# A change to a kernel

A Trainium2 kernel in raw Bass. Each change is traced through the code before it is run; then its result is given, and at the end why.

## The inputs

From the reference program:

~~~python
kernel_name = 'mk_flamingo_gated_d1_seqx_r4_47a221'
~~~

The reference program's inputs, by name, type and shape:

~~~text
x: float32 [8, 512, 256]
ctx_1024: float32 [8, 512, 256]
mask_Bx1x1xS2_ff0: float32 [8, 1, 1, 512]
g_xattn: float32 [1]
g_ffn: float32 [1]
L0_xattn_cq_w: float32 [256, 256]
L0_xattn_cq_b: float32 [256]
L0_xattn_ck_w: float32 [256, 256]
L0_xattn_ck_b: float32 [256]
L0_xattn_cv_w: float32 [256, 256]
L0_xattn_cv_b: float32 [256]
L0_xattn_co_w: float32 [256, 256]
L0_xattn_co_b: float32 [256]
L0_xattn_co_g: float32 [256]
L0_xattn_co_be: float32 [256]
L0_xattn_sq_w: float32 [256, 256]
L0_xattn_sq_b: float32 [256]
L0_xattn_sk_w: float32 [256, 256]
L0_xattn_sk_b: float32 [256]
L0_xattn_sv_w: float32 [256, 256]
L0_xattn_sv_b: float32 [256]
L0_xattn_so_w: float32 [256, 256]
L0_xattn_so_b: float32 [256]
L0_xattn_so_g: float32 [256]
L0_xattn_so_be: float32 [256]
L0_xattn_fi_w: float32 [256, 1024]
L0_xattn_fi_b: float32 [1024]
L0_xattn_fo_w: float32 [1024, 256]
L0_xattn_fo_b: float32 [256]
L0_xattn_fo_g: float32 [256]
L0_xattn_fo_be: float32 [256]
L0_ffn_rms_weight: float32 [256]
L0_ffn_gate_w: float32 [8, 256]
L0_ffn_w1: float32 [8, 896, 256]
L0_ffn_w2: float32 [8, 256, 896]
L0_ffn_w3: float32 [8, 896, 256]
~~~

## The kernel

This version passes the check below. Parts that the changes do not touch are left out, as marked.

~~~python
import concourse.bass as bass
from concourse import mybir
from contextlib import ExitStack
F32 = mybir.dt.float32
F32R = mybir.dt.float32r
BF16 = mybir.dt.bfloat16
U32 = mybir.dt.uint32
I32 = mybir.dt.int32
ALU = mybir.AluOpType
ACT = mybir.ActivationFunctionType
AX = mybir.AxisListType
P = 128
B, S, D = 8, 512, 256
H, DH = 16, 16
F = 1024
I = 896
NE = 8
QT = S // P
KD = D // P
KF = F // P
# ... lines 21 to 23 left out
HALF = P // 2
# ... lines 25 to 28 left out
GT = 3
GR = GT * P
T = B * S
STEPS = (2 * T + NE * (GR - 1)) // GR
STEPS += STEPS % 2
CAP = T + GR
ROW_MASK, ROW_MAX = 3 * DH, 3 * DH + 2
def split_products(hi_l, lo_l, hi_r, lo_r):
    return [(hi_l, hi_r), (hi_l, lo_r), (lo_l, hi_r)]
def mixer_phase(nc, ctx, A, scratch):
    sb = lambda name, shape, dt=F32: ctx.enter_context(nc.sbuf_tensor(name, shape, dt))
    sem_list = []
    def sem(name):
        s = ctx.enter_context(nc.semaphore(name))
        sem_list.append(s)
        return s
    ident, topv, slots, tanh_g = A["ident"], A["topv"], A["slots"], A["tanh_g"]
    experts, running = A["experts"], A["running"]
    w_hi = sb("w_hi", [P, 8, KD, D], F32R)
    w_lo = sb("w_lo", [P, 8, KD, D], F32R)
    fi_hi = sb("fi_hi", [P, KD, F], F32R)
    fi_lo = sb("fi_lo", [P, KD, F], F32R)
    fo_hi = sb("fo_hi", [P, KF, D], F32R)
    fo_lo = sb("fo_lo", [P, KF, D], F32R)
    gate_hi = sb("gate_hi", [P, KD, NE], F32R)
    gate_lo = sb("gate_lo", [P, KD, NE], F32R)
    rows = {n: sb("row_" + n, [P, D]) for n in ROW_NAMES}
# ... lines 56 to 62 stand in the diff
    fi_col = lambda mt: cols[:, 4 * KD + mt:4 * KD + mt + 1]
    with nc.sbuf_tensor("w_raw", [P, 8, KD, D], F32) as w_raw, \
            nc.sbuf_tensor("fi_raw", [P, KD, F], F32) as fi_raw, \
            nc.sbuf_tensor("fo_raw", [P, KF, D], F32) as fo_raw, \
            nc.sbuf_tensor("gate_raw", [P, KD, NE], F32) as gate_raw, \
            nc.sbuf_tensor("g_raw", [P, 2], F32) as g_raw, \
            nc.semaphore("weights_in") as weights_in, \
            nc.semaphore("hi_made") as hi_made, \
            nc.semaphore("lo_made") as lo_made, \
            nc.semaphore("ident_zero") as ident_zero, \
            nc.semaphore("ident_made") as ident_made, \
            nc.semaphore("iota_made") as iota_made, \
            nc.semaphore("tanh_made") as tanh_made, \
            nc.Block() as block:
        raws = [(w_raw[:, j], w_hi[:, j], w_lo[:, j]) for j in range(8)]
        raws += [(fi_raw[:, :, :], fi_hi[:, :, :], fi_lo[:, :, :]),
                 (fo_raw[:, :, :], fo_hi[:, :, :], fo_lo[:, :, :]),
                 (gate_raw[:, :, :], gate_hi[:, :, :], gate_lo[:, :, :])]
        @block.sync
        def _(sp):
            sp.dma_start(w_raw[:, :, :, :], A["attn_w"]).then_inc(weights_in, 16)
            sp.dma_start(fi_raw[:, :, :], A["fi_w"]).then_inc(weights_in, 16)
            sp.dma_start(fo_raw[:, :, :], A["fo_w"]).then_inc(weights_in, 16)
            sp.dma_start(gate_raw[:, :, :], A["gate_w"]).then_inc(weights_in, 16)
            sp.dma_start(cols[:, :], A["cols"]).then_inc(weights_in, 16)
            for n in ROW_NAMES:
                sp.dma_start(rows[n][:, :], A[n].partition_broadcast(P)).then_inc(weights_in, 16)
            sp.dma_start(g_raw[:, 0:1], A["g_xattn"].partition_broadcast(P)).then_inc(weights_in, 16)
            sp.dma_start(g_raw[:, 1:2], A["g_ffn"].partition_broadcast(P)).then_inc(weights_in, 16)
        n_loads = 5 + len(ROW_NAMES) + 2
        @block.scalar
        def _(act):
            act.wait_ge(weights_in, 16 * n_loads)
            act.activation(tanh_g[:, :], g_raw[:, :], ACT.Tanh).then_inc(tanh_made, 1)
# ... lines 97 to 107 left out
        def _(pool):
# ... lines 109 to 120 left out
            pool.tensor_scalar(first_row[:, :], experts[:, :], float(CAP), 0.0, ALU.mult, ALU.add)
# ... lines 122 to 127 left out
    in_lo = work[:, KF * S:2 * KF * S].rearrange("p (m n) -> p m n", m=KF)
    a_hi = sb("a_hi", [P, KD, S], F32R)
    a_lo = sb("a_lo", [P, KD, S], F32R)
    c_hi = sb("c_hi", [P, KD, S], F32R)
    c_lo = sb("c_lo", [P, KD, S], F32R)
    x_tok = sb("x_tok", [P, QT, D])
    n_tok = sb("n_tok", [P, QT, D])
    h_tok = sb("h_tok", [P, QT, D])
    vaug = sb("vaug", [P, QT, H, 2 * DH])
    probs = sb("probs", [P, 4, 2, S])
    ev = sb("ev", [P, NG, S])
    nmf = ev[0:G, NG - 1]
    negmax = sb("negmax", [P, NG, QT, G])
    nm_hi = sb("nm_hi", [G, S], F32R)
    nm_lo = sb("nm_lo", [G, S], F32R)
    words = lambda ap: ap.bitcast(F32)
    mask_row, mask_hi, mask_lo = ev[0:1, NG - 1], nm_hi[0:1, :], nm_lo[0:1, :]
    ones_row = kz[ROW_MAX:ROW_MAX + 1, 0, 0, :]
    zero_row = kz[HALF:HALF + 1, 0, 0, :]
    stats = sb("stats", [P, QT, 6])
    mv = sb("mv", [P, QT, 2])
    var_eps = sb("var_eps", [P, QT])
    rstd = sb("rstd", [P, QT])
    sumsq = sb("sumsq", [P, QT])
    rden = sb("rden", [P, QT, H])
# ... lines 153 to 164 stand in the diff
    with nc.semaphore("cleared") as cleared, nc.semaphore("ones_placed") as ones_placed, \
            nc.Block() as block:
        @block.vector
        def _(dve):
            dve.memset(kz[:, :, :, :].bitcast(F32), 0.0).then_inc(cleared, 1)
            dve.memset(work[:, :].bitcast(F32), 0.0).then_inc(cleared, 1)
            dve.memset(vaug[:, :, :, :], 0.0).then_inc(cleared, 1)
            dve.memset(ones_r.bitcast(F32), 1.0).then_inc(cleared, 1)
            dve.wait_ge(cleared, 3)
            dve.memset(vaug[:, :, :, DH:DH + 1], 1.0)
        @block.sync
        def _(sp):
            sp.wait_ge(cleared, 4)
            for half in range(2):
                for t in range(2):
                    sp.dma_start(words(kz[HALF * half + ROW_MAX + t:HALF * half + ROW_MAX + t + 1, :, half, :]),
                                 words(ones_r).unsqueeze(1).to_broadcast([1, NP_, S])).then_inc(ones_placed, 16)
            sp.wait_ge(ones_placed, 64)
    scattered = ctx.enter_context(nc.semaphore("scattered"))
    x_in = sem("x_in")
    ctx_in = sem("ctx_in")
    mask_in = sem("mask_in")
    mask_made = sem("mask_made")
    var_made = sem("var_made")
    rstd_made = sem("rstd_made")
# ... lines 190 to 230 left out
    slots_made = sem("slots_made")
# ... lines 232 to 236 left out
    with nc.Fori(0, B) as b:
        with nc.Block() as block:
            @block.sync
            def _(sp):
                sp.dma_start(h_tok[:, :, :], A["ctx"][b]).then_inc(ctx_in, 16)
                sp.dma_start(x_tok[:, :, :], A["x"][b]).then_inc(x_in, 16)
                sp.dma_start(mask_row, A["mask"][b]).then_inc(mask_in, 16)
                for l in range(2):
# ... lines 245 to 248 left out
                    for half in range(2):
                        for t in range(2):
                            src = ((mask_hi, mask_lo)[t] if l == 0 else zero_row)
                            sp.dma_start(words(kz[HALF * half + ROW_MASK + t:HALF * half + ROW_MASK + t + 1, :, half, :]),
                                         words(src).unsqueeze(1).to_broadcast([1, NP_, S])).then_inc(k_filled, 16)
                        for t in range(4):
                            src = ones_row if t < 2 else zero_row
                            sp.dma_start(words(qst[HALF * half + ROW_MASK + t:HALF * half + ROW_MASK + t + 1, :, :]),
                                         words(src).unsqueeze(1).to_broadcast([1, NP_, S])).then_inc(q_filled, 16)
                    for what in range(2):
                        for mt in range(KD):
# ... lines 260 to 263 left out
                            for i in range(H // KD):
                                pair, half = (H // KD * mt + i) // 2, i % 2
                                for t in range(3):
                                    at = slice(HALF * half + DH * t, HALF * half + DH * t + DH)
                                    dst = qst[at, pair, :] if what else kz[at, pair, half, :]
                                    sp.dma_start(words(dst), words(parts[t][DH * i:DH * i + DH, mt])) \
                                        .then_inc((k_filled, q_filled)[what], 16)
                    for g in range(NG):
                        sp.wait_ge(nm_lo_made, NG * l + g + 1)
                        for j in range(G):
                            for t in range(2):
                                at = HALF * (j % 2) + ROW_MAX + t
                                sp.dma_start(words(qst[at:at + 1, 2 * g + j // 2, :]),
# ... lines 277 to 279 left out
                sp.dma_start(scratch["res"][b], x_tok[:, :, :]).then_inc(stored, 16)
                sp.wait_ge(stored, 16)
            @block.gpsimd
            def _(pool):
                chain = [0]
                def link(ins):
                    chain[0] += 1
                    ins.then_inc(pool_chain, 1)
                    pool.wait_ge(pool_chain, chain[0])
# ... lines 289 to 292 left out
                def add_beta(n, name):
                    for qt in range(QT):
                        pool.wait_ge(affine_mul, QT * n + qt + 1)
                        pool.tensor_tensor(n_tok[:, qt], h_tok[:, qt], rows[name][:, :], ALU.add) \
                            .then_inc(normed, 1)
                def residual(n, name):
                    pool.wait_ge(tr_in, KD * (n + 1))
                    for qt in range(QT):
                        pool.tensor_tensor(n_tok[:, qt], n_tok[:, qt], rows[name][:, :], ALU.add) \
                            .then_inc(res_made, 1)
                pool.wait_ge(mask_in, 16)
                pool.tensor_scalar(mask_row, mask_row, 1.0 / SCALE, 0.0, ALU.mult, ALU.add) \
# ... lines 305 to 333 left out
                pool.wait_ge(slots_made, 1)
                for s in range(2):
                    for qt in range(QT):
                        n = QT * s + qt
                        pool.indirect_dma_start(
                            out=scratch["xs"], in_=n_tok[:, qt], in_offset=None,
                            out_offset=bass.IndirectOffsetOnAxis(ap=slot_now[:, n:n + 1], axis=0)) \
# ... lines 341 to 343 left out
            def _(act):
# ... lines 345 to 354 left out
                for l in range(2):
# ... lines 356 to 374 left out
                    for g in range(NG):
                        for s in range(8):
# ... lines 377 to 380 left out
                            act.activation(probs[:, s % 4], ps[:, 2 * (s % 2):2 * (s % 2) + 2],
# ... lines 382 to 397 left out
                for qt in range(QT):
                    act.wait_ge(normed, 4 * QT + qt + 1)
                    act.activation(ev[:, qt, 0:D], h_tok[:, qt], ACT.Square,
# ... lines 401 to 403 left out
            def _(dve):
                chain = [0]
                def link(ins):
                    chain[0] += 1
                    ins.then_inc(dve_chain, 1)
                    return chain[0]
                def settle():
                    dve.wait_ge(dve_chain, chain[0])
                def statistics(src):
                    for qt in range(QT):
                        link(dve.bn_stats(stats[:, qt], src[:, qt]))
                    settle()
                    for qt in range(QT):
                        link(dve.bn_aggr(mv[:, qt], stats[:, qt]))
                    settle()
                    dve.tensor_scalar(var_eps[:, :], mv[:, :, 1], LN_EPS, None, ALU.add) \
                        .then_inc(var_made, 1)
                def normalise(dst, src, n):
                    dve.wait_ge(rstd_made, n + 1)
                    for qt in range(QT):
                        yield qt, dve.tensor_scalar(dst[:, qt], src[:, qt], mv[:, qt, 0:1],
                                                    rstd[:, qt:qt + 1], ALU.subtract, ALU.mult)
# ... lines 426 to 435 left out
                def close(n, gamma):
                    for qt in range(QT):
                        dve.wait_ge(o_mm, QT * n + qt + 1)
                        dve.wait_ge(res_made, QT * n + qt + 1)
                        dve.tensor_tensor(h_tok[:, qt], ps[:, o_bank(n, qt), 0:D], n_tok[:, qt],
                                          ALU.add).then_inc(h_made, 1)
                    dve.wait_ge(h_made, QT * (n + 1))
                    statistics(h_tok)
                    for qt, ins in normalise(h_tok, h_tok, n + 1):
                        link(ins)
                    settle()
                    for qt in range(QT):
                        dve.tensor_tensor(h_tok[:, qt], h_tok[:, qt], rows[gamma][:, :],
                                          ALU.mult).then_inc(affine_mul, 1)
# ... lines 450 to 455 left out
                for l in range(2):
                    if l == 1:
                        lo_of_in(1, 6)
                    for what in range(2):
                        for mt in range(KD):
                            n = 4 * l + 2 * what + mt
                            dve.wait_ge(qk_hi_made, n + 1)
                            dve.scalar_tensor_tensor(
                                (k_lo, q_lo)[what][:, mt], ps[:, (2, 0)[what] + mt],
                                col_of(l, what, mt), (k_hi, q_hi)[what][:, mt].bitcast(F32),
                                ALU.add, ALU.subtract).then_inc(qk_lo_made, 1)
                    for kt in range(QT):
                        dve.wait_ge(v_mm, QT * l + kt + 1)
                        half = kt % 2
                        dve.tensor_tensor(
                            vaug[:, kt, :, 0:DH],
                            ps[:, V_BANK[kt], 0:D].rearrange("p (h d) -> p h d", d=DH),
                            rows[("cv_b", "sv_b")[l]][:, :].rearrange("p (h d) -> p h d", d=DH),
                            ALU.add).then_inc(v_made, 1)
                    for n in range(16 * NG):
# ... lines 476 to 478 left out
                        dve.tensor_reduce(negmax[:, g, qt, j:j + 1], ps[:, 4 + n % 2], AX.X,
                                          ALU.max, negate=True).then_inc(max_made, 1)
                    for qt in range(QT):
                        dve.wait_ge(at_tr, QT * l + qt + 1)
                        src = ps[:, qt].rearrange("p (h d) -> p h d", d=2 * DH)
                        link(dve.reciprocal(rden[:, qt], src[:, :, DH]))
                        settle()
                        dve.tensor_tensor(h_tok[:, qt].rearrange("p (h d) -> p h d", d=DH),
                                          src[:, :, 0:DH],
                                          rden[:, qt].unsqueeze(2).to_broadcast([P, H, DH]),
                                          ALU.mult).then_inc(at_norm, 1)
# ... lines 490 to 496 left out
                for qt in range(QT):
                    dve.wait_ge(normed, 3 * QT + qt + 1)
                    link(dve.scalar_tensor_tensor(x_tok[:, qt], n_tok[:, qt], tanh_g[:, 0:1],
                                                  x_tok[:, qt], ALU.mult, ALU.add))
                settle()
                statistics(x_tok)
                for qt, ins in normalise(h_tok, x_tok, 4):
                    ins.then_inc(normed, 1)
                dve.wait_ge(normed, 5 * QT)
                for qt in range(QT):
                    dve.scalar_tensor_tensor(x_tok[:, qt], h_tok[:, qt], tanh_g[:, 1:2],
                                             x_tok[:, qt], ALU.mult, ALU.add).then_inc(out_made, 1)
                dve.wait_ge(sq_made, QT)
                dve.tensor_scalar(var_eps[:, :], sumsq[:, :], 1.0 / D, RMS_EPS, ALU.mult,
                                  ALU.add).then_inc(var_made, 1)
                dve.wait_ge(rstd_made, 6)
                for qt in range(QT):
                    dve.scalar_tensor_tensor(n_tok[:, qt], h_tok[:, qt], rstd[:, qt:qt + 1],
                                             rows["rms"][:, :], ALU.mult, ALU.mult) \
                        .then_inc(normed, 1)
                lo_of_in(3, 2)
                dve.wait_ge(lg_mm, 1)
                link(dve.tensor_copy(logits[:, :, :],
                                     ps[:, 4, 0:QT * NE].rearrange("p (q e) -> p q e", q=QT)))
                settle()
                for qt in range(QT):
                    link(dve.max(max8[:, qt], logits[:, qt]))
                settle()
                for qt in range(QT):
# ... lines 526 to 532 stand in the diff
                    link(dve.tensor_tensor(
                        onehot[:, s], experts[:, :].unsqueeze(1).to_broadcast([P, QT, NE]),
                        chosen_f[:, :, s].unsqueeze(2).to_broadcast([P, QT, NE]), ALU.is_equal))
                settle()
                dve.tensor_tensor(picks[:, :, :], onehot[:, 0], onehot[:, 1], ALU.add) \
                    .then_inc(picks_made, 1)
                dve.wait_ge(rank_mm, 1)
                for qt in range(QT):
# ... lines 541 to 562 stand in the diff
                def turn(src, bank, ready, base, done):
                    for mt in range(KD):
                        for qt in range(QT):
                            if mt == 0:
                                pe.wait_ge(ready, base + qt + 1)
                            ins = pe.transpose(ps[:, bank + mt, qt * P:(qt + 1) * P],
                                               src[:, qt, mt * P:(mt + 1) * P], ident[:, :])
                        ins.then_inc(done, 1)
                def product(out, left, right):
                    terms = [(l_, r_) for ls, rs in zip(left, right)
                             for l_, r_ in split_products(*ls, *rs)]
                    for n, (l_, r_) in enumerate(terms):
                        ins = pe.matmul(out, l_, r_, start=n == 0, stop=n == len(terms) - 1)
                    return ins
                pe.wait_ge(ctx_in, 16)
                for mt in range(KD):
                    for qt in range(QT):
                        ins = pe.transpose(ps[:, mt, qt * P:(qt + 1) * P],
                                           h_tok[:, qt, mt * P:(mt + 1) * P], ident[:, :])
                    ins.then_inc(tr_ctx, 1)
                turn(n_tok, 6, normed, 0, tr_in)
                for l in range(2):
                    if l == 0:
                        src_hi, src_lo = c_hi, c_lo
                        pe.wait_ge(c_lo_made, KD)
# ... lines 588 to 603 left out
                    for kt in range(QT):
# ... lines 605 to 607 left out
                        product(ps[:, V_BANK[kt], 0:D],
                                [(src_hi[:, k, c], src_lo[:, k, c]) for k in range(KD)],
                                [(w(V, w_hi, k, slice(0, D)), w(V, w_lo, k, slice(0, D)))
# ... lines 611 to 629 left out
                    def values(g, kt):
# ... lines 631 to 634 left out
                        for j in range(G):
                            half, i = j % 2, j // 2
                            ins = pe.matmul(ps[32 * j:32 * j + 32, 6], vaug[:, kt, G * g + j],
                                            probs[:, (2 * kt + i) % 4, half], start=kt == 0,
# ... lines 639 to 675 left out
                    for qt in range(QT):
                        c = slice(qt * P, (qt + 1) * P)
                        product(ps[:, o_bank(l, qt), 0:D],
                                [(c_hi[:, k, c], c_lo[:, k, c]) for k in range(KD)],
                                [(w(O, w_hi, k, slice(0, D)), w(O, w_lo, k, slice(0, D)))
# ... lines 681 to 690 left out
                for qt in range(QT):
                    c = slice(qt * P, (qt + 1) * P)
                    product(ps[:, o_bank(2, qt), 0:D],
                            [(in_hi[:, k, c], in_lo[:, k, c]) for k in range(KF)],
                            [(fo_hi[:, k], fo_lo[:, k]) for k in range(KF)]).then_inc(o_mm, 1)
                turn(n_tok, 2, normed, 5 * QT, tr_in)
                pe.wait_ge(a_lo_made, 4 * KD)
                for qt in range(QT):
                    c = slice(qt * P, (qt + 1) * P)
                    ins = product(ps[:, 4, qt * NE:(qt + 1) * NE],
                                  [(a_hi[:, k, c], a_lo[:, k, c]) for k in range(KD)],
                                  [(gate_hi[:, k], gate_lo[:, k]) for k in range(KD)])
                ins.then_inc(lg_mm, 1)
                pe.wait_ge(picks_made, 1)
                flat = picks[:, :, :].rearrange("p q e -> p (q e)")
                pe.matmul(ps[:, 5, 0:QT * NE], before[:, :], flat, start=True, stop=True)
                pe.matmul(ps[:, 5, QT * NE:2 * QT * NE], ones_sq[:, :], flat, start=True, stop=True) \
                    .then_inc(rank_mm, 1)
        nc.all_engine_barrier(sems_to_clear=range(sem_list[0].num, sem_list[-1].num + 1))
ROW_NAMES = ["cv_b", "co_b", "co_g", "co_be", "sv_b", "so_b", "so_g", "so_be", "fo_b", "fo_g",
             "fo_be", "rms"]
V_BANK = (4, 5, 6, 7)
def o_bank(n, qt):
    return qt if n < 2 else (6, 7, 0, 1)[qt]
def expert_phase(nc, ctx, A, scratch):
# ... lines 716 to 722 stand in the diff
    with nc.sbuf_tensor("steps_f", [P, STEPS], F32) as steps_f, \
            nc.sbuf_tensor("firsts", [P, NE], F32) as firsts, \
# ... lines 725 to 730 stand in the diff
            nc.Block() as block:
        @block.gpsimd
        def _(pool):
            pool.iota(steps_f[:, :], pattern=[[1, STEPS]], base=0, channel_multiplier=0,
                      allow_small_or_imprecise_dtypes=True).then_inc(iota_s, 1)
        @block.vector
        def _(dve):
            n = [0]
            def step(ins):
                n[0] += 1
                ins.then_inc(chain_sem, 1)
                dve.wait_ge(chain_sem, n[0])
            count = running[:, QT]
            step(dve.tensor_copy(counts_i[:, :], count))
            dve.memset(zeros[:, :, :], 0.0).then_inc(counts_made, 1)
            dve.wait_ge(iota_s, 1)
            over = past[:, :, 0:T // GR + 1]
            j = steps_f[:, 0:T // GR + 1]
            step(dve.tensor_scalar(found[:, 0, 0:T // GR + 1], j, float(GR), None, ALU.mult))
            step(dve.tensor_tensor(over, count.unsqueeze(2).to_broadcast([P, NE, T // GR + 1]),
                                   found[:, 0, 0:T // GR + 1].unsqueeze(1)
                                   .to_broadcast([P, NE, T // GR + 1]), ALU.is_gt))
            step(dve.tensor_reduce(need[:, :], over, AX.X, ALU.add))
            step(dve.tensor_copy(upto[:, 0], need[:, :]))
            for r, reach in enumerate((1, 2, 4)):
                step(dve.tensor_copy(upto[:, r + 1, 0:reach], upto[:, r, 0:reach]))
                step(dve.tensor_tensor(upto[:, r + 1, reach:], upto[:, r, reach:],
                                       upto[:, r, 0:NE - reach], ALU.add))
            step(dve.tensor_tensor(past[:, :, :],
                                   steps_f[:, :].unsqueeze(1).to_broadcast([P, NE, STEPS]),
                                   upto[:, 3].unsqueeze(2).to_broadcast([P, NE, STEPS]), ALU.is_ge))
            by_step = past[:, :, :].rearrange("p e n -> p n e")
            expert, begun, spare, inside, row = (found[:, m] for m in range(5))
            step(dve.tensor_reduce(expert, by_step, AX.X, ALU.add))
            step(dve.tensor_scalar(spare, expert, float(NE), None, ALU.is_ge))
            step(dve.tensor_scalar(expert, expert, float(NE - 1), None, ALU.min))
            step(dve.tensor_tensor(past[:, :, :], past[:, :, :],
                                   need[:, :].unsqueeze(2).to_broadcast([P, NE, STEPS]), ALU.mult))
            step(dve.tensor_reduce(begun, by_step, AX.X, ALU.add))
            step(dve.tensor_tensor(inside, steps_f[:, :], begun, ALU.subtract))
            step(dve.tensor_scalar(found[:, 5], spare, -1.0, 1.0, ALU.mult, ALU.add))
            step(dve.tensor_tensor(inside, inside, found[:, 5], ALU.mult))
            step(dve.tensor_scalar(inside, inside, float(GR), None, ALU.mult))
# ... lines 774 to 783 stand in the diff
            for e in range(NE):
                at = sp.value_load(counts_i[0:1, e:e + 1], min_val=0, max_val=T)
                sp.dma_start(scratch["xs"][bass.ds(at + e * CAP, GR), :]
                             .rearrange("(t p) d -> p t d", p=P), zeros[:, :, :]).then_inc(padded, 16)
            sp.wait_ge(padded, 16 * NE)
    w_raw = sb("we_raw", [P, 3, KD * I])
    w_hi = sb("we_hi", [P, 2, 3, KD * I], F32R)
    w_lo = sb("we_lo", [P, 2, 3, KD * I], F32R)
    x_raw = sb("x_raw", [P, 2, GT, D])
    x_hi = sb("x_hi", [P, 2, KD, GR], F32R)
    x_lo = sb("x_lo", [P, 2, KD, GR], F32R)
    silu = sb("silu", [P, 2, GR])
    u_f = sb("u_f", [P, 2, GR])
    u_hi = sb("u_hi", [P, KI, GR], F32R)
    u_lo = sb("u_lo", [P, KI, GR], F32R)
    eo = sb("eo_sb", [P, GT, D])
    raw_in = [sem(f"raw_in{c}") for c in range(3)]
    x_in = [sem("x_in0"), sem("x_in1")]
    whi_made = sem("whi_made")
    wlo_made = sem("wlo_made")
    xt_mm = sem("xt_mm")
    xhi_made = sem("xhi_made")
    xlo_made = sem("xlo_made")
    up_mm = sem("up_mm")
    silu_made = sem("silu_made")
    u_made = sem("u_made")
# ... lines 810 to 812 left out
    eo_made = sem("eo_made")
    eo_out = sem("eo_out")
    def wait(eng, s, value):
        if not isinstance(value, int) or value > 0:
            eng.wait_ge(s, value)
    def over_steps(eng, body, prologue=None):
        for k in range(2):
            body(0, k, False)
        with eng.Fori(1, STEPS // 2 - 1) as i:
            for k in range(2):
                body(i, k, False)
        for k in range(2):
            body(STEPS // 2 - 1, k, k == 1)
    with nc.Block() as block:
        @block.sync
        def _(sp):
            def body(i, k, last):
                n = i * 2 + k
                e = sp.value_load(table[0:1, 0, bass.ds(n, 1)], min_val=0, max_val=NE - 1)
                r = sp.value_load(table[0:1, 1, bass.ds(n, 1)], min_val=0, max_val=NE * CAP - GR)
                wait(sp, xt_mm, n * 2 - 2)
                sp.dma_start(x_raw[:, k], scratch["xs"][bass.ds(r, GR), :]
                             .rearrange("(t p) d -> p t d", p=P)).then_inc(x_in[k], 16)
                for c in range(3):
                    wait(sp, wlo_made, n * 3 - 2 + c)
                    sp.dma_start(w_raw[:, c], A["experts_w"][bass.ds(e, 1), c]
# ... lines 839 to 841 left out
        def _(dve):
            def split(n, k, c):
                wait(dve, raw_in[c], n * 16 + 16)
                if c == 2:
                    wait(dve, down_kt, n * KI - KI)
                dve.tensor_copy(w_hi[:, k, c], w_raw[:, c]).then_inc(whi_made, 1)
                wait(dve, whi_made, n * 3 + c + 1)
                dve.tensor_tensor(w_lo[:, k, c], w_raw[:, c], w_hi[:, k, c].bitcast(F32),
                                  ALU.subtract).then_inc(wlo_made, 1)
            def lo_of_x(n, k, mt):
                wait(dve, xhi_made, n * 2 + mt + 1)
                dve.tensor_tensor(x_lo[:, k, mt], ps[:, 7, 0:GR], x_hi[:, k, mt].bitcast(F32),
# ... lines 854 to 858 left out
            def body(i, k, last):
                n = i * 2 + k
                for it in range(KI):
                    slot = (k + it) % 2
                    wait(dve, silu_made, n * KI + it + 1)
                    wait(dve, up_mm, n * (2 * KI) + 2 * it + 2)
                    wait(dve, ulo_made, n * KI + it - 1)
                    dve.tensor_tensor(u_f[:, slot], ps[:, 2 * slot + 1, 0:GR], silu[:, slot],
                                      ALU.mult).then_inc(u_made, 1)
                    if last:
                        continue
                    if it % 2 and it < 6:
                        split(n + 1, 1 - k, it // 2)
                    if it in (3, 5):
                        lo_of_x(n + 1, 1 - k, (it - 3) // 2)
            over_steps(dve, body)
        @block.gpsimd
        def _(pool):
            def body(i, k, last):
                n = i * 2 + k
                for it in range(KI):
                    slot = (k + it) % 2
                    wait(pool, uhi_made, n * KI + it + 1)
                    pool.tensor_tensor(u_lo[:, it], u_f[:, slot], u_hi[:, it].bitcast(F32),
                                       ALU.subtract).then_inc(ulo_made, 1)
            over_steps(pool, body)
        @block.scalar
        def _(act):
            def hi_of_x(n, k, mt):
                wait(act, xt_mm, n * 2 + mt + 1)
                act.activation(x_hi[:, k, mt], ps[:, 7, 0:GR], ACT.Copy).then_inc(xhi_made, 1)
            def hi_of_u(n, k, it):
                wait(act, u_made, n * KI + it + 1)
                wait(act, down_kt, n * KI + it + 1 - KI)
                act.activation(u_hi[:, it], u_f[:, (k + it) % 2], ACT.Copy).then_inc(uhi_made, 1)
            def put_out(n):
# ... lines 895 to 904 stand in the diff
            def body(i, k, last):
                n = i * 2 + k
                for it in range(KI):
                    slot = (k + it) % 2
                    wait(act, up_mm, n * (2 * KI) + 2 * it + 1)
                    wait(act, u_made, n * KI + it - 1)
                    act.activation(silu[:, slot], ps[:, 2 * slot, 0:GR], ACT.Silu) \
                        .then_inc(silu_made, 1)
                    if it:
                        hi_of_u(n, k, it - 1)
                    if it == 1 and not (isinstance(n, int) and n == 0):
                        put_out(n - 1)
                    if it in (3, 5) and not last:
                        hi_of_x(n + 1, 1 - k, (it - 3) // 2)
                hi_of_u(n, k, KI - 1)
            over_steps(act, body)
            put_out(STEPS - 1)
            act.wait_ge(eo_out, 16 * STEPS)
        @block.tensor
        def _(pe):
            def turn_rows(i, n, k, mt):
                if mt == 0:
                    wait(pe, x_in[k], i * 16 + 16)
                wait(pe, xlo_made, n * 2 + mt)
                for t in range(GT):
# ... lines 930 to 932 left out
            def up(n, k, it):
                slot = (k + it) % 2
                wait(pe, u_made, n * KI + it - 1)
                for c in range(2):
                    if it == 0:
                        wait(pe, wlo_made, n * 3 + c + 1)
# ... lines 939 to 942 left out
                    for m, (left, right) in enumerate(terms):
                        ins = pe.matmul(ps[:, 2 * slot + c, 0:GR], left, right, start=m == 0,
                                        stop=m == len(terms) - 1)
                    ins.then_inc(up_mm, 1)
            def down(n, k, it):
                if it == 0:
                    wait(pe, wlo_made, n * 3 + 3)
                    wait(pe, eo_made, n)
                wait(pe, ulo_made, n * KI + it + 1)
                w2 = slice(it * D, (it + 1) * D)
                for t in range(GT):
                    rows = slice(t * P, (t + 1) * P)
                    terms = split_products(u_hi[:, it, rows], u_lo[:, it, rows],
                                           w_hi[:, k, 2, w2], w_lo[:, k, 2, w2])
                    for m, (left, right) in enumerate(terms):
                        ins = pe.matmul(ps[:, 4 + t, 0:D], left, right, start=it == 0 and m == 0,
                                        stop=it == KI - 1 and m == len(terms) - 1)
                ins.then_inc(down_kt, 1)
            turn_rows(0, 0, 0, 0)
            turn_rows(0, 0, 0, 1)
            def body(i, k, last):
                n = i * 2 + k
                wait(pe, xlo_made, n * 2 + 2)
                for it in range(KI):
                    up(n, k, it)
                    if it >= 2:
                        down(n, k, it - 2)
                    if it in (2, 4) and not last:
                        turn_rows(i + k, n + 1, 1 - k, (it - 2) // 2)
                down(n, k, KI - 2)
                down(n, k, KI - 1)
            over_steps(pe, body)
# ... lines 975 to 981 stand in the diff
    res = sb("res_sb", [P, 2, QT, D])
    picked_in = [sem("picked_in0"), sem("picked_in1")]
    res_in = [sem("res_in0"), sem("res_in1")]
    gap_made, exp_made, share_made, sum_made, out_sent = (
        sem(n) for n in ("gap_made", "share_exp", "share_made", "sum_made", "out_sent"))
    with nc.Block() as block:
        @block.sync
        def _(sp):
            for b in range(B):
                if b >= 2:
                    sp.wait_ge(out_sent, 16 * (b - 1))
                sp.dma_start(res[:, b % 2], scratch["res"][b]).then_inc(res_in[b % 2], 16)
                if b:
                    sp.wait_ge(sum_made, 2 * QT * b)
                    sp.dma_start(out[b - 1], res[:, (b - 1) % 2]).then_inc(out_sent, 16)
            sp.wait_ge(sum_made, 2 * QT * B)
            sp.dma_start(out[B - 1], res[:, (B - 1) % 2]).then_inc(out_sent, 16)
            sp.wait_ge(out_sent, 16 * B)
        @block.gpsimd
        def _(pool):
            for b in range(B):
                if b >= 2:
                    pool.wait_ge(sum_made, 2 * QT * (b - 1))
                for m in range(2 * QT):
                    n = 2 * QT * b + m
                    pool.indirect_dma_start(
                        out=picked[:, b % 2, m // QT, m % QT], out_offset=None, in_=scratch["eo"],
                        in_offset=bass.IndirectOffsetOnAxis(ap=slots[:, n:n + 1], axis=0)) \
# ... lines 1010 to 1015 left out
        def _(dve):
            dve.tensor_tensor(tmp[:, 0], topv[:, :, 1], topv[:, :, 0], ALU.subtract) \
                .then_inc(gap_made, 1)
            dve.wait_ge(exp_made, 1)
            dve.tensor_scalar(share[:, 0], tmp[:, 1], 1.0, None, ALU.add).then_inc(share_made, 1)
            dve.wait_ge(share_made, 1)
            dve.reciprocal(share[:, 1], share[:, 0]).then_inc(share_made, 1)
            dve.wait_ge(share_made, 2)
            dve.tensor_scalar(share[:, 2], share[:, 1], tanh_g[:, 1:2], None, ALU.mult) \
                .then_inc(share_made, 1)
            dve.wait_ge(share_made, 3)
            dve.tensor_tensor(share[:, 3], share[:, 2], tmp[:, 1], ALU.mult).then_inc(share_made, 1)
            dve.wait_ge(share_made, 4)
            for b in range(B):
                k = b % 2
                dve.wait_ge(res_in[k], 16 * (b // 2 + 1))
                dve.wait_ge(picked_in[k], 16 * 2 * QT * (b // 2 + 1))
                for s in range(2):
                    if s:
                        dve.wait_ge(sum_made, QT * (2 * b + 1))
                    for qt in range(QT):
                        n = QT * b + qt
                        dve.scalar_tensor_tensor(res[:, k, qt], picked[:, k, s, qt],
                                                 share[:, 2 + s, n:n + 1], res[:, k, qt],
                                                 ALU.mult, ALU.add).then_inc(sum_made, 1)
def build(nc, A, out):
    with ExitStack() as ctx:
        sb = lambda name, shape, dt=F32: ctx.enter_context(nc.sbuf_tensor(name, shape, dt))
# ... lines 1044 to 1054 stand in the diff
            mixer_phase(nc, phase, A, scratch)
        with ExitStack() as phase:
            expert_phase(nc, phase, A, scratch)
        with ExitStack() as phase:
            combine_phase(nc, phase, A, scratch, out)
def kernel(**inputs):
    import numpy as np
    import concourse.bacc as bacc
    from concourse.bass_utils import run_bass_kernel_spmd
    nc = bacc.Bacc("TRN2", target_bir_lowering=False, num_devices=1)
    arrays, A = {}, {}
    def give(name, a):
        a = np.ascontiguousarray(a)
        arrays["in_" + name] = a
        A[name] = nc.dram_tensor("in_" + name, a.shape, mybir.dt.from_np(a.dtype),
                                 kind="ExternalInput").ap()
    def stack(w):
        return w.reshape(-1, P, w.shape[1]).transpose(1, 0, 2)
    X = {k[len("L0_xattn_"):]: np.asarray(v) for k, v in inputs.items() if k.startswith("L0_xattn_")}
    tokens = lambda a: np.asarray(a).reshape(B, QT, P, D).transpose(0, 2, 1, 3)
    give("x", tokens(inputs["x"]))
    give("ctx", tokens(inputs["ctx_1024"]))
    give("mask", np.asarray(inputs["mask_Bx1x1xS2_ff0"]).reshape(B, 1, S))
    give("attn_w", np.stack([stack(X[a + n + "_w"])
                             for a in "cs" for n in "qkvo"], axis=1))
    E1, E2, E3 = (np.asarray(inputs["L0_ffn_w" + n]) for n in "123")
# ... lines 1081 to 1083 left out
    give("fi_w", stack(X["fi_w"]))
    give("fo_w", stack(X["fo_w"]))
    give("gate_w", stack(np.asarray(inputs["L0_ffn_gate_w"]).T))
    give("cols", np.concatenate([X[a + n + "_b"].reshape(KD, P)
                                 for a in "cs" for n in "kq"] + [X["fi_b"].reshape(KF, P)]).T)
    for n in ROW_NAMES:
        give(n, X[n] if n != "rms" else inputs["L0_ffn_rms_weight"])
    give("g_xattn", inputs["g_xattn"])
    give("g_ffn", inputs["g_ffn"])
    out = nc.dram_tensor("out", [B, P, QT, D], F32, kind="ExternalOutput").ap()
    build(nc, A, out)
    r = run_bass_kernel_spmd(nc, [arrays], core_ids=[0])
    return r.results[0]["out"].transpose(0, 2, 1, 3).reshape(B, S, D)
~~~

## The check

Each version is built for the chip and then run in the instruction-level simulator with its race detector on. The run must end, and the outputs must be finite and agree with the reference within bounds. A version can fail by a data race, a semaphore race, a deadlock, NaN or inf, wrong values, a read of memory that it has not written, or a refusal by the build. The simulator fills memory that was never written with NaN and refuses most reads of bytes that still belong to an earlier tile.

## Change 1, to the kernel above

~~~diff
--- before.py
+++ after.py
@@ -56,7 +56,7 @@
     cols = sb("cols", [P, 4 * KD + KF])
     neg_half = sb("neg_half", [P, QT])
     Q, K, V, O = 0, 1, 2, 3
-    first_row = sb("first_row", [P, NE])
+    first_row = A["first_row"]
     before = sb("before", [P, P], BF16)
     ones_sq = sb("ones_sq", [P, P], BF16)
     col_of = lambda l, which, mt: cols[:, 4 * l + 2 * which + mt:4 * l + 2 * which + mt + 1]
@@ -153,12 +153,13 @@
     logits = sb("logits", [P, QT, NE])
     max8 = sb("max8", [P, QT, 8])
     idx8 = sb("idx8", [P, QT, 8], U32)
-    chosen_f = sb("chosen_f", [P, QT, 2])
-    onehot = sb("onehot", [P, 2, QT, NE])
+    small = lambda at, n: probs[:, 0, 0, at:at + n]
+    onehot = small(0, 64).rearrange("p (s q e) -> p s q e", s=2, q=QT)
+    weighed = small(64, 64).rearrange("p (s q e) -> p s q e", s=2, q=QT)
+    place = small(128, 32).rearrange("p (q e) -> p q e", q=QT)
+    chosen_f = small(160, 2 * QT).rearrange("p (q s) -> p q s", q=QT)
+    slot_f = small(168, 2 * QT)
     picks = sb("picks", [P, QT, NE], BF16)
-    place = sb("place", [P, QT, NE])
-    weighed = sb("weighed", [P, 2, QT, NE])
-    slot_f = sb("slot_f", [P, 2 * QT])
     slot_now = sb("slot_now", [P, 2 * QT], U32)
     ps = ctx.enter_context(nc.psum_tensor("ps", [P, 8, S], F32))
     ones_r = nm_hi[0:1, :]
@@ -526,7 +527,7 @@
                     link(dve.max_index(idx8[:, qt], max8[:, qt], logits[:, qt]))
                 settle()
                 link(dve.tensor_copy(topv[:, bass.ds(b * QT, QT), :], max8[:, :, 0:2]))
-                link(dve.tensor_copy(chosen_f[:, :, :], idx8[:, :, 0:2]))
+                link(dve.tensor_copy(chosen_f, idx8[:, :, 0:2]))
                 link(dve.tensor_copy(running[:, 0], running[:, QT]))
                 settle()
                 for s in range(2):
@@ -541,22 +542,22 @@
                     link(dve.tensor_tensor(running[:, qt + 1], ps[:, 5, (QT + qt) * NE:(QT + qt + 1) * NE],
                                            running[:, qt], ALU.add))
                     settle()
-                link(dve.tensor_tensor(place[:, :, :],
+                link(dve.tensor_tensor(place,
                                        ps[:, 5, 0:QT * NE].rearrange("p (q e) -> p q e", q=QT),
                                        running[:, 0:QT], ALU.add))
                 settle()
-                link(dve.tensor_tensor(place[:, :, :], place[:, :, :],
+                link(dve.tensor_tensor(place, place,
                                        first_row[:, :].unsqueeze(1).to_broadcast([P, QT, NE]),
                                        ALU.add))
                 settle()
                 for s in range(2):
-                    link(dve.tensor_tensor(weighed[:, s], onehot[:, s], place[:, :, :], ALU.mult))
+                    link(dve.tensor_tensor(weighed[:, s], onehot[:, s], place, ALU.mult))
                 settle()
-                link(dve.tensor_reduce(slot_f[:, :], weighed[:, :, :, :].rearrange("p s q e -> p (s q) e"),
+                link(dve.tensor_reduce(slot_f, small(64, 64).rearrange("p (n e) -> p n e", e=NE),
                                        AX.X, ALU.add))
                 settle()
-                link(dve.tensor_copy(slots[:, bass.ds(b * 2 * QT, 2 * QT)], slot_f[:, :]))
-                dve.tensor_copy(slot_now[:, :], slot_f[:, :]).then_inc(slots_made, 1)
+                link(dve.tensor_copy(slots[:, bass.ds(b * 2 * QT, 2 * QT)], slot_f))
+                dve.tensor_copy(slot_now[:, :], slot_f).then_inc(slots_made, 1)
                 settle()
             @block.tensor
             def _(pe):
@@ -716,7 +717,7 @@
     sb = lambda name, shape, dt=F32: ctx.enter_context(nc.sbuf_tensor(name, shape, dt))
     sem = lambda name: ctx.enter_context(nc.semaphore(name))
     ident, experts, running = A["ident"], A["experts"], A["running"]
-    table = sb("table", [P, 3, STEPS], I32)
+    table = sb("table", [P, 2, STEPS], I32)
     counts_i = sb("counts_i", [P, NE], I32)
     zeros = sb("zeros", [P, GT, D])
     ps = ctx.enter_context(nc.psum_tensor("ps_e", [P, 8, 512], F32))
@@ -725,6 +726,9 @@
             nc.sbuf_tensor("need", [P, NE], F32) as need, \
             nc.sbuf_tensor("upto", [P, 4, NE], F32) as upto, \
             nc.sbuf_tensor("past", [P, NE, STEPS], F32) as past, \
+            nc.sbuf_tensor("above", [P, 2 * B * QT, NE], F32) as above, \
+            nc.sbuf_tensor("shift", [P, NE], F32) as shift, \
+            nc.sbuf_tensor("moved", [P, 2 * B * QT], F32) as moved, \
             nc.sbuf_tensor("found", [P, 6, STEPS], F32) as found, \
             nc.semaphore("iota_s") as iota_s, nc.semaphore("chain") as chain_sem, \
             nc.semaphore("counts_made") as counts_made, nc.semaphore("padded") as padded, \
@@ -774,10 +778,18 @@
             step(dve.scalar_tensor_tensor(row, expert, float(CAP), inside, ALU.mult, ALU.add))
             step(dve.tensor_copy(table[:, 0], expert))
             step(dve.tensor_copy(table[:, 1], row))
-            step(dve.tensor_tensor(row, row, found[:, 5], ALU.mult))
-            step(dve.tensor_scalar(inside, steps_f[:, :], float(GR), float(NE * CAP), ALU.mult, ALU.add))
-            step(dve.tensor_tensor(inside, inside, spare, ALU.mult))
-            step(dve.tensor_tensor(table[:, 2], row, inside, ALU.add))
+            slots = A["slots"][:, :]
+            n_slots = 2 * B * QT
+            step(dve.tensor_tensor(above[:, :, :], slots.unsqueeze(2).to_broadcast([P, n_slots, NE]),
+                                   A["first_row"][:, :].unsqueeze(1).to_broadcast([P, n_slots, NE]),
+                                   ALU.is_ge))
+            step(dve.tensor_scalar(shift[:, 1:NE], need[:, 0:NE - 1], float(GR), float(-CAP),
+                                   ALU.mult, ALU.add))
+            step(dve.memset(shift[:, 0:1], 0.0))
+            step(dve.tensor_tensor(above[:, :, :], above[:, :, :],
+                                   shift[:, :].unsqueeze(1).to_broadcast([P, n_slots, NE]), ALU.mult))
+            step(dve.tensor_reduce(moved[:, :], above[:, :, :], AX.X, ALU.add))
+            step(dve.tensor_tensor(A["picks"][:, :], slots, moved[:, :], ALU.add))
         @block.sync
         def _(sp):
             sp.wait_ge(counts_made, 1)
@@ -895,10 +907,8 @@
                 wait(act, down_kt, n * KI + KI)
                 wait(act, eo_out, n * 16)
                 act.activation(eo[:, :, :], ps[:, 4:4 + GT, 0:D], ACT.Copy).then_inc(eo_made, 1)
-                r = act.value_load(table[0:1, 2, bass.ds(n, 1)], min_val=0,
-                                   max_val=NE * CAP + (STEPS - 1) * GR)
-                wait(act, eo_made, n * 1 + 1)
-                act.dma_start(scratch["eo"][bass.ds(r, GR), :].rearrange("(t p) d -> p t d", p=P),
+                wait(act, eo_made, n + 1)
+                act.dma_start(scratch["eo"][bass.ds(n * GR, GR), :].rearrange("(t p) d -> p t d", p=P),
                               eo[:, :, :]).then_inc(eo_out, 16)
             hi_of_x(0, 0, 0)
             hi_of_x(0, 0, 1)
@@ -975,7 +985,7 @@
 def combine_phase(nc, ctx, A, scratch, out):
     sb = lambda name, shape, dt=F32: ctx.enter_context(nc.sbuf_tensor(name, shape, dt))
     sem = lambda name: ctx.enter_context(nc.semaphore(name))
-    topv, slots, tanh_g = A["topv"], A["slots"], A["tanh_g"]
+    topv, slots, tanh_g = A["topv"], A["picks"], A["tanh_g"]
     share = sb("share", [P, 4, B * QT])
     tmp = sb("share_tmp", [P, 2, B * QT])
     picked = sb("picked", [P, 2, 2, QT, D])
@@ -1044,11 +1054,13 @@
         A["ident"] = sb("ident", [P, P])
         A["tanh_g"] = sb("tanh_g", [P, 2])
         A["topv"] = sb("topv", [P, B * QT, 2])
-        A["slots"] = sb("slots", [P, B * 2 * QT], U32)
+        A["slots"] = sb("slots", [P, B * 2 * QT])
+        A["picks"] = sb("picks_at", [P, B * 2 * QT], U32)
         A["experts"] = sb("experts", [P, NE])
+        A["first_row"] = sb("first_row", [P, NE])
         A["running"] = sb("running", [P, QT + 1, NE])
         xs = nc.dram_tensor("xs", [NE * CAP, D], F32).ap()
-        eo = nc.dram_tensor("eo", [NE * CAP + STEPS * GR, D], F32).ap()
+        eo = nc.dram_tensor("eo", [STEPS * GR, D], F32).ap()
         res = nc.dram_tensor("res", [B, P, QT, D], F32).ap()
         scratch = {"xs": xs, "eo": eo, "res": res}
         with ExitStack() as phase:
~~~

### Trace

1. The hunks, in order.
 - Mixer: `first_row` becomes `A["first_row"]`.
 - Mixer: `onehot`, `weighed`, `place`, `chosen_f` and `slot_f` become views of `probs[:, 0, 0, ...]`. `picks` and `slot_now` stay.
 - DVE routing code: the same instructions, on views.
 - Expert: `table` goes from 3 rows to 2.
 - Expert: temporaries `above` [P,64,8], `shift` [P,8] and `moved` [P,64].
 - Expert DVE: four steps for `table[:, 2]` go; six steps arrive, ending in `A["picks"]`.
 - `put_out`: the `value_load` goes, and the store goes to `n * GR`.
 - Combine: `slots` is `A["picks"]`.
 - Build: `slots` is F32, `picks_at` U32 and `first_row` are new, `eo` is [STEPS*GR, D].

2. View layout. `small(at, n)` selects n floats of the first 512-float row of `probs`. `onehot` is 0..63 (2*4*8), `weighed` 64..127, `place` 128..159, `chosen_f` 160..167, `slot_f` 168..175. None overlap. The reduce reads `small(64, 64)` as [P,8,8], with n = s*4+q, which is the old `(s q)` order. The output `slot_f` is [P,8]. `probs` is made before the lambda and is F32, like the tensors it replaces. These are SBUF operands of DVE with partitions from dim 0, so they are legal.

3. Does the first DVE write into `probs` meet attention traffic in the same trip? ACT writes `probs[:, s % 4]` and PE reads it in `values`. The first new write is `tensor_copy(chosen_f, ...)`, after `dve.wait_ge(lg_mm, 1)`. That increment is on the last gate matmul, issued by PE after every `values` call. The Trainium skill states that matmuls start and complete in program order, so the reads have ended. ACT's writes precede the PE matmuls that consume them. DVE has also waited `at_tr` up to 8 for normalising attention, and the output chain follows it. The printed ACT tail writes `ev`, not `probs`. ACT lines 382 to 397 are left out, and nothing is claimed of them.

4. Does the next trip's ACT write meet a late read of the views? The last reads are of `slot_f`. The first copy, to `slots`, is linked and settled. The second, `dve.tensor_copy(slot_now[:, :], slot_f).then_inc(slots_made, 1)`, is outside the chain, so `settle()` does not cover it. Pool does `pool.wait_ge(slots_made, 1)` before its scatter, and `nc.all_engine_barrier(...)` stands inside the Fori. Pool reaches it only after that copy completes, and ACT starts trip b+1 only after the barrier. Closed by the pool wait.

5. Same-engine dependencies inside the views. The skill warns that DVE order alone does not make read-after-write safe. `chosen_f` is linked and settled before `is_equal`; both `onehot` halves are settled before `picks`; `place` is settled after each of its two writes; `weighed` before the reduce; `slot_f` before both copies. `picks` reads `onehot`, and nothing rewrites `onehot` in the trip. All waits remain in place.

6. `first_row`. Pool writes it with `pool.tensor_scalar(first_row[:, :], experts[:, :], float(CAP), ...)` in the setup block, now into the persistent tensor. The key is set in `build` before `mixer_phase`. It holds e*CAP, where CAP = 4096+384 = 4480. The expert-phase reader comes after the mixer's per-trip barriers, so it is written before it is read.

7. `slots` as F32. The largest value lies below 8*4480 = 35840, exact in fp32. Eight trips write columns 8b..8b+7, which cover all 64. Each copy is settled before the barrier, so the expert phase reads no unwritten column. The scatter into `xs` still takes U32 `slot_now`.

8. Is the arithmetic right? `need[e]` counts j with count > 384j, which is ceil(count/384). `begun` for a step of expert e is the sum of `need` over earlier experts, so rank r of expert e is computed at step begun + r//384, and its row in the compact `eo` is 384*begun + r. The new code has shift[0] = 0 and shift[m] = 384*need[m-1] - 4480. A slot 4480e + r with r < 4480 satisfies `is_ge` for m = 0..e, so moved = 384*(need[0]+...+need[e-1]) - 4480e. The sum is 384*begun + r. Example: need = (3,2,..), e = 2, r = 10: 8970 + (1152-4480) + (768-4480) = 1930 = 5*384+10. Correct.

9. Empty experts and spare steps. With need[m-1] = 0 the shift is -4480, and the next expert begins at the same step, as `begun` says. STEPS = (8192+3064)//384 = 29, made 30. The needs sum to at most 29, so at least one step is spare. A spare step reads expert 7 at row 7*CAP, whose rows are scattered or zero-padded, and now stores in its own rows n*384.., which no `picks` value names. So dropping the old dump region overwrites nothing useful.

10. The six new DVE steps. Shapes: `slots` [P,64] and `first_row` [P,8] broadcast to [P,64,8]; `shift[:, 1:8]` takes `need[:, 0:7]`; the reduce gives [P,64]. Each is wrapped in `step`, which increments `chain_sem` and waits, the memset too. `need` is not rewritten after its reduce. Inputs are F32; the final add writes U32 from nonnegative exact integers. The removed `table[:, 2]` line likewise wrote an integer tile from F32 inputs. In-place `above` is elementwise at identical addresses. `spare` and `found[:, 5]` are still formed before their remaining uses.

11. `table` has two rows. SP reads rows 0 and 1. Row 2's only printed reader was the removed ACT `value_load`. No semaphore went with it.

12. `put_out`. Body(0,1) calls it with n = 0: waits `down_kt` 7, `eo_made` 1, and stores rows 0..383. In the loop i = 1..13: at i = 7, k = 0, n = 13, rows 4992..5375. At i = 1, k = 0, n = 1, rows 384..767. The last is n = 29: 11136..11519, and `eo` has 11520 rows. Could a dynamic n that is 2i+k-1 trouble the range analysis? The old code put the same n in `bass.ds(n, 1)`. The new expression is a positive multiple of it over the same loop range, and its range 1..26 fits. `n + 1` equals `n * 1 + 1`. The `eo` SBUF reuse is still held by `wait(act, eo_out, n * 16)`: one DMA at a time on that semaphore.

13. Combine. The gather reads U32 `A["picks"]` column 8b + 4s + qt, the layout of `slots`. All 64 are written in the first expert block and waited for by `step`; the later blocks follow. The greatest index is below 29*384, and all 30 steps have landed by `act.wait_ge(eo_out, 16 * STEPS)`.

14. Space. The mixer loses 32+256+128+256+32 = 704 bytes and gains 256 for `picks_at`; `first_row` only moves. The expert phase keeps about 161.5 KB of large tensors, and the 2 KB of temporaries is released before `we_raw`. The space closes.

15. Weighing. No fault was reached. The riskiest new access is the unchained `slot_now` copy reading `slot_f` inside `probs` before the next trip's exponentials. It is closed by `pool.wait_ge(slots_made, 1)` ahead of the in-loop barrier. The remaining uncertainty is in the left-out attention lines and in how the builder takes the views and the loop-register offset. The forecast is that the version passes.

Verdict before the run: it passes the check (chance of passing: 90 in 100).

### Result

The version passed the check.

## Why change 1 passed

A near version was refused by the build:

~~~text
AssertionError: ran out of SBUF while allocating tensor weighed (dt.float32[128, 2, 4, 8]); need 256B, have 64B (base=229280, top=229344)
  line 1105, in kernel: build(nc, A, out)
  line 1066, in build: mixer_phase(nc, phase, A, scratch)
  line 160, in mixer_phase: weighed = sb("weighed", [P, 2, QT, NE])
  line 39, in <lambda>: sb = lambda name, shape, dt=F32: ctx.enter_context(nc.sbuf_tensor(name, shape, dt))
~~~

From that version to this one (the hunks that bear on the fault; 2 others are left out):

~~~diff
--- before.py
+++ after.py
@@ -154,10 +154,11 @@
     max8 = sb("max8", [P, QT, 8])
     idx8 = sb("idx8", [P, QT, 8], U32)
-    chosen_f = sb("chosen_f", [P, QT, 2])
-    onehot = sb("onehot", [P, 2, QT, NE])
+    small = lambda at, n: probs[:, 0, 0, at:at + n]
+    onehot = small(0, 64).rearrange("p (s q e) -> p s q e", s=2, q=QT)
+    weighed = small(64, 64).rearrange("p (s q e) -> p s q e", s=2, q=QT)
+    place = small(128, 32).rearrange("p (q e) -> p q e", q=QT)
+    chosen_f = small(160, 2 * QT).rearrange("p (q s) -> p q s", q=QT)
+    slot_f = small(168, 2 * QT)
     picks = sb("picks", [P, QT, NE], BF16)
-    place = sb("place", [P, QT, NE])
-    weighed = sb("weighed", [P, 2, QT, NE])
-    slot_f = sb("slot_f", [P, 2 * QT])
     slot_now = sb("slot_now", [P, 2 * QT], U32)
     ps = ctx.enter_context(nc.psum_tensor("ps", [P, 8, S], F32))
~~~

The tightest place is the mixer's SBUF budget. The change adds `picks_at` in `build`, 64 U32 columns or 256 bytes, which stays live through `mixer_phase`; `slots` keeps its size and `first_row` only moves.

The near version kept the five small tensors. At `weighed` its base was 229280 and its top 229344, so 64 bytes remained for 256. With `slot_f` and `slot_now`, 32 bytes each, it would have ended at 229600, exactly 256 past the top. Taking off `picks_at` gives 229344, so by this count the kernel before the change filled the space exactly.

`small = lambda at, n: probs[:, 0, 0, at:at + n]` and the five views remove 32 + 256 + 128 + 256 + 32 = 704 bytes. By the same count, the mixer's allocations end at 228896, with 448 to spare. The deciding rule, that live allocations must fit below `top`, comes from the message.

Sharing `probs` is sound because the views are disjoint in floats 0 to 175. DVE first writes them after `dve.wait_ge(lg_mm, 1)`, behind PE's attention matmuls in program order, as the Trainium skill states for the tensor engine. The unchained `slot_f` read is held by `pool.wait_ge(slots_made, 1)` and the barrier in the loop. A version with the views but without those waits was not run.

On a chip. No chip run of this version is shown, and a pass in the simulator leaves that open.

The trace in hindsight. The forecast was right. 

Step 14 decided the space question: 704 bytes leave and 256 arrive in the mixer, a net saving of 448. It did not see that the earlier kernel had no room left, so it ranked the `slot_f` overlap as the riskiest place in step 15. Steps 3 and 4 close that overlap with printed waits. Steps 8, 9 and 12 recount correctly: 1930 for the example slot, at most 29 needed steps, last rows 11136 to 11519.

The pass settles for the simulator the doubts in step 15 about the left-out attention lines, the views and the loop offset. Step 3 had left ACT lines 382 to 397 open and claimed nothing of them, and step 12 inferred from the printed code that range analysis would take the new offset.

To carry over. When a change adds a persistent SBUF tensor beneath a nearly full phase, add up what that phase gains and frees in bytes. When scratch becomes views of a larger buffer, check that the views are disjoint and that waits order them against the buffer's uses on both sides.
